# A change to a kernel

A Trainium2 kernel in raw Bass. Each change is traced through the code before it is run; then its result is given, and at the end why.

## The inputs

From the reference program:

~~~python
kernel_name = 'mk_gnn_preln_d2_gnn_r8_7c23f2'
~~~

The reference program's inputs, by name, type and shape:

~~~text
x: float32 [1250, 512]
src: int32 [20000]
dst: int32 [20000]
edge_attr_64: float32 [20000, 64]
L0_gnn_eps: float32 []
L0_gnn_W1: float32 [512, 1024]
L0_gnn_b1: float32 [1024]
L0_gnn_g1: float32 [1024]
L0_gnn_be1: float32 [1024]
L0_gnn_W2: float32 [1024, 512]
L0_gnn_b2: float32 [512]
L0_gnn_g2: float32 [512]
L0_gnn_be2: float32 [512]
L1_gnn_W1: float32 [1088, 512]
L1_gnn_b1: float32 [512]
L1_gnn_W2: float32 [512, 512]
L1_gnn_b2: float32 [512]
L1_gnn_W3: float32 [1024, 512]
L1_gnn_b3: float32 [512]
L1_gnn_W4: float32 [512, 512]
L1_gnn_b4: float32 [512]
L1_gnn_gamma: float32 [512]
L1_gnn_beta: float32 [512]
~~~

## The kernel

This version passes the check below. Parts that the changes do not touch are left out, as marked.

~~~python
from contextlib import ExitStack
import concourse.bass as bass
from concourse import mybir
ALU = mybir.AluOpType
ACT = mybir.ActivationFunctionType
F32 = mybir.dt.float32
F32R = mybir.dt.float32r
F16 = mybir.dt.float16
I16 = mybir.dt.int16
I32 = mybir.dt.int32
AX = mybir.AxisListType
P = 128
NODES, DIM, HID0, EDGE_DIM = 1250, 512, 1024, 64
EDGES = 20000
NT = -(-NODES // P)
NP = NT * P
# ... lines 17 to 20 left out
TILES = -(-EDGES // (GROUP * RING * P)) * GROUP * RING
GROUPS = TILES // GROUP
PAIRS = TILES // 2
# ... lines 24 to 38 left out
SLOT = 3
ASLOT = 3
# ... lines 41 to 54 left out
IDLE_SUMS, IDLE_AG = (2, 9, 0), 8
PW = 2 * P
EDGE_PAIRS = -(-EDGES // PW)
LAST = (EDGE_PAIRS - 1) // 2
EDGE_TILES = -(-EDGES // P)
# ... lines 60 to 66 stand in the diff
assert NODES <= NW <= NP
LN_EPS = BN_EPS = 1e-5
Z_MAX = 20.0
SQ_SCALE = 2.0 ** 33
SQ_BACK = 2.0 ** -66
# ... lines 72 to 80 left out
def gnn_kernel(nc, x, src_cols, dst_cols, dst_rows, edge_attr_t, eps, cols, rows, w01, w02,
               w1, w2, w3, w4, out):
    ctx = ExitStack()
    with ctx:
        place = [nc.sbuf_base + (-nc.sbuf_base) % 64]
        def sb(name, shape, dt=F32, at=None):
            size = 2 if dt in (F16, I16) else 4
            for n in shape[1:]:
                size *= n
            if at is None:
                at = place[0]
                place[0] += size + (-size) % 32
            return nc.alloc_sbuf_tensor_at(name, shape, dt, offset=at), at + size + (-size) % 32
        X, _ = sb("x_nodes", [P, NT, DIM])
        h_at = place[0]
        H, agg_at = sb("h_nodes", [P, NT, DIM])
        AGG, _ = sb("agg_nodes", [P, NT, DIM])
        t1_at = place[0]
        T1, _ = sb("act_t", [P, KD, NP])
        h1t_at = place[0]
        H1T, _ = sb("hidden_t", [P, KH, NP])
        wa_at = place[0]
# ... lines 103 to 106 left out
        W2_HI, _ = sb("w2_hi", [P, KD, DIM], F32R)
        W2_LO, _ = sb("w2_lo", [P, KD, DIM], F32R)
        WE_HI, _ = sb("we_hi", [P, DIM], F32R)
        WE_LO, w2_end = sb("we_lo", [P, DIM], F32R)
        b2_at = place[0]
        B2_R, _ = sb("b2_parts", [P, DIM], F32R)
        ONES_R, _ = sb("ones", [P, P], F32R)
        rows_at = place[0]
        ROWS, _ = sb("rows", [P, 5, DIM])
        IDENT, _ = sb("ident", [P, P])
        SRC, _ = sb("src", [P, TILES], I32)
        DST, _ = sb("dst", [P, TILES], I32)
        REL_G, _ = sb("dst_in_group", [P, TILES])
        FROM_LOW, _ = sb("from_low", [P, GROUPS])
        BELOW_LOW, _ = sb("below_low", [P, GROUPS])
        RANGE, _ = sb("tile_range", [1, R_WORDS * GROUPS], I32)
        MIN_ROW, _ = sb("lowest_row", [1, HALVES * GROUPS], I32)
        ANY, _ = sb("any_more", [1, 2 * HALVES + 1], I32)
        ONEHOT, _ = sb("onehot", [P, 2, 2, P], F32R)
        XHOT_R, _ = sb("onehot_extra_r", [P, 2, P], F32R)
        COLS, _ = sb("cols", [P, NCOLS])
        STATS, _ = sb("stats", [P, NT, 12])
        BSTATS, _ = sb("bn_stats", [P, KH, 6 * BLOCKS])
        MV, _ = sb("bn_mean_var", [P, KH, 2])
        LN_MV, _ = sb("ln_mean_var", [P, NT, 2])
        NBIAS, _ = sb("ln_bias", [P, NT])
        RSTD, _ = sb("rstd", [P, NT])
        TMP, _ = sb("tmp", [P, 5, NT])
        SCALE, _ = sb("bn_scale", [P, KH])
        SHIFT, _ = sb("bn_shift", [P, KH])
        EPS1, _ = sb("eps1", [P, 1])
        CONST, _ = sb("consts", [P, 2])
        PLACE, _ = sb("partition", [P, 1])
        iota_at = place[0]
        IOTA, _ = sb("iota", [P, NP])
# ... lines 142 to 149 stand in the diff
        DST_G, at = sb("dst_groups", [GROUPS, GROUP * P], I32, at=t1_at)
        RNG_G, at = sb("range_groups", [GROUPS, R_WORDS], I32, at=at)
        LOW2, at = sb("lowest_of_half", [GROUPS, HALVES], at=at)
        SPREAD, at = sb("lowest_on_diagonal", [GROUPS, GROUPS, HALVES], at=at)
        HIGH2, at = sb("highest_of_half", [GROUPS, HALVES], at=at)
        SPAN, at = sb("span", [GROUPS, HALVES], at=at)
        PASSED, at = sb("stretches_passed", [GROUPS, HALVES, MORE_MAX], at=at)
        NEG_DW, at = sb("minus_stretches", [P, MORE_MAX + 1], at=at)
# ... lines 158 to 162 left out
        NEG_TILE, at = sb("minus_tiles", [GROUPS, NT - 1], at=at)
        TILES_BELOW, at = sb("tiles_below", [GROUPS, 2, NT - 1], at=at)
        LOWS, at = sb("lowest_of_all", [GROUPS, HALVES * GROUPS], at=at)
        NEAR, at = sb("lowest_near", [GROUPS, 2, HALVES, HALVES * GROUPS], at=at)
        REACHED, at = sb("reached_by", [GROUPS, HALVES], at=at)
        RANGES_I, at = sb("ranges_int", [P, GROUPS, R_WORDS], I32, at=at)
        RANGES, at = sb("ranges", [P, GROUPS, R_WORDS], at=at)
        WINDOW, at = sb("in_window", [P, GROUPS], at=at)
        DSTF, at = sb("dst_f", [P, TILES], at=at)
        NEXT_G, at = sb("in_next_g", [P, TILES], at=at)
        SRC_I, at = sb("src_parts_int", [P, 2, TILES], I32, at=at)
        SRC_F, at = sb("src_parts", [P, 2, TILES], at=at)
        KEY, at = sb("key", [P, TILES], at=at)
        NEG_KEY, at = sb("minus_key", [P, TILES], at=at)
        NEG_LO, at = sb("minus_src_low", [P, TILES], at=at)
        WIDE_KEY, at = sb("wide_key", [P, TILES], at=at)
        REL_MIN, at = sb("dst_from_lowest", [P, TILES], at=at)
        assert at <= h1t_at
        LO_F, HI_F = SRC_F[:, 0, :], SRC_F[:, 1, :]
        COUNTS, at = sb("edge_counts", [P, NT, AW], I16, at=h1t_at)
        A_LO, at = sb("diagonal_lo", [P, ASLOT, P], F32R, at=at)
        LEFT_MAX, at = sb("left_max", [P, NT], at=at)
        FLAG, at = sb("row_has_left", [P, NT], F32R, at=at)
        AHEAD, at = sb("rows_ahead", [P, NT], F32R, at=at)
        SPARE_ROW, at = sb("spare_row", [P, NT], at=at)
        BELOW, at = sb("below", [P, P], F32R, at=at)
        assert at <= h1t_at + 4 * KH * NP
        KHOT, at = sb("key_onehot", [P, SLOT, MADE, KEYS], F16, at=wa_at)
        SHOT, at = sb("src_onehot", [P, SLOT, MADE, P], F16, at=at)
        ABS_D, at = sb("distances", [P, 2, KEYS + P], F16, at=at)
        HOTS_A, at = sb("both_onehots", [P, SLOT, KEYS + P], F16, at=at)
        XKHOT, at = sb("key_onehot_extra", [P, 2, KEYS], F16, at=at)
        XSHOT, at = sb("src_onehot_extra", [P, 2, P], F16, at=at)
        IOTA_H, at = sb("iota_half", [P, KEYS], F16, at=at)
        IOTA_K, at = sb("iota_wide_key", [P, NT, DW], at=at)
        assert at <= w2_end
        LEFT_I, _ = sb("digits_left_int", [P, NT, NP], I16, at=wa_at)
        LEFT, at = sb("digits_left", [P, NT, NP], F16, at=wa_at)
        SPARE_HOT, at = sb("spare_onehot", [P, NT, P], F32R, at=at)
        SPARE_HOT_H, at = sb("spare_onehot_half", [P, NT, P], F16, at=at)
        assert at <= w2_end
        A_HI, at = sb("counts_hi", [P, ASLOT, NP], F32R, at=wb_at)
        DIAG, at = sb("counts_diagonal", [P, 2, P], at=at)
        assert at <= w2_at
        H0_HI, _ = sb("h0_hi", [P, NT, DIM], F32R, at=agg_at)
        H0_LO, _ = sb("h0_lo", [P, NT, DIM], F32R, at=h_at)
        W2_RAW, WE_RAW = AGG[:, 0:KD, :], AGG[:, KD, :]
        W01_LO, _ = sb("w01_lo", [P, KD, HID0], F32R, at=wa_at)
        W01_HI, at = sb("w01_hi", [P, KD, HID0], F32R, at=w2_at)
        assert at <= w2_end
        W02_LO, _ = sb("w02_lo", [P, KH, DIM], F32R, at=wb_at)
        W02_HI, at = sb("w02_hi", [P, KH, DIM], F32R, at=agg_at)
        assert at <= t1_at
        Z0_HI, _ = sb("z0_t_hi", [P, KD, NP], F32R, at=t1_at)
# ... lines 217 to 220 left out
        H1_LO, _ = sb("hidden_lo", [P, KH, NP], F32R, at=h1t_at)
# ... lines 222 to 226 left out
        HT_HI, _ = sb("h_t_hi", [P, KD, NP], F32R, at=t1_at)
        HT_LO, _ = sb("h_t_lo", [P, KD, NP], F32R, at=h1t_at + 4 * KD * NP)
        W1_LO, _ = sb("w1_lo", [P, 2 * KD, DIM], F32R, at=wa_at)
        W1_HI, _ = sb("w1_hi", [P, 2 * KD, DIM], F32R, at=wb_at)
        PST, _ = sb("p_stage", [P, NT, DIM], at=h1t_at)
        EA, at = sb("mish1_work", [P, KD, PW], at=t1_at)
        EB, at = sb("mish2_work", [P, 2, DIM], at=at)
        HF, at = sb("h_full", [P, KD, PW], at=at)
        MSG, at = sb("message", [P, 2, DIM], at=at)
        MSG_HI, at = sb("message_hi", [P, 2, DIM], F32R, at=at)
        assert at <= h1t_at
        GP, at = sb("gather_pq", [P, 2 * SLOTS, DIM], at=h1t_at)
        AT_R, at = sb("edge_attr_parts", [P, SLOTS, PW], F32R, at=at)
        assert at <= h1t_at + 4 * KD * NP
        H_HI, at = sb("h_hi", [P, 2, KD, PW], F32R, at=h1t_at + 4 * KD * NP)
        H_LO, at = sb("h_lo", [P, 2, KD, PW], F32R, at=at)
        MSG_LO, at = sb("message_lo", [P, 2, DIM], F32R, at=at)
        assert at <= h1t_at + 4 * KH * NP
        EARLY_A, at = sb("mish1_work_early", [P, KD, PW], at=agg_at)
        EARLY_F, at = sb("h_full_early", [P, KD, PW], at=at)
        EARLY_HI, at = sb("h_hi_early", [P, KD, PW], F32R, at=at)
        EARLY_LO, at = sb("h_lo_early", [P, KD, PW], F32R, at=at)
# ... lines 249 to 259 left out
        AG_HI, _ = sb("agg_t_hi", [P, KD, NP], F32R, at=h1t_at + 4 * KD * NP)
        AG_LO, at = sb("agg_t_lo", [P, KD, NP], F32R, at=w2_at)
# ... lines 262 to 276 left out
        def u_part(b, o, n=1):
            first = KD * b + o
            return (UP_0, UP_1, UP_2)[first // 6][:, first % 6:first % 6 + n, :]
        BANKS = ctx.enter_context(nc.psum_tensor("banks", [P, 8, 512], F32))
        Z1, SEG, Z2 = BANKS[:, 0:2, :], BANKS[:, 2:4, :], BANKS[:, 4:8, :]
        TR = BANKS[:, 0:4, :]
        Z1v = Z1[:, :, :].rearrange("p b (c e) -> p (b c) e", c=2)
        FINAL_SEG = BANKS[:, 0, :]
        FINAL_WORK, FINAL_MSG = EA[:, 0:2, :], HF[:, 0:2, :]
# ... lines 286 to 292 stand in the diff
        idx_in, small_in, w01_in, w02_in = (sem(n) for n in ("idx_in", "small_in", "w01_in", "w02_in"))
        x_in = [sem(f"x_in{g}") for g in range(LG)]
        split_in, w1_in, w3a_in, w3_in, w4_in = (sem(n) for n in ("split_in", "w1_in", "w3a_in", "w3_in", "w4_in"))
        w3a_hi, w3a_lo, up_moved, rows_used = (sem(n) for n in ("w3a_hi_made", "w3a_lo_made", "up_moved", "rows_used"))
        low_spread, low_sent, any_made, counts_zero = (sem(n) for n in
            ("low_spread", "low_sent", "any_made", "counts_zero"))
        range_out, range_in, ranges_in, range_ready, extremes_made, table_made, table_summed = (sem(n) for n in
            ("range_out", "range_in", "ranges_in", "range_ready", "extremes_made", "table_made", "table_summed"))
        pool_const, dve_const, dve_chain = (sem(n) for n in ("pool_const", "dve_const", "dve_chain"))
        var_ready, std_ready, h_ready = (sem(n) for n in ("var_ready", "std_ready", "h_ready"))
        src_ready, key_ready, src_hot, key_hot, hot_act, distance_made = (sem(n) for n in
            ("src_ready", "key_ready", "src_hot", "key_hot", "hot_act", "distance_made"))
        counted, counts_added, x_added, h0_hi, h0_lo = (sem(n) for n in
            ("counted", "counts_added", "x_added", "h0_hi", "h0_lo"))
        diag_made, a_raw, a_hi, a_lo, z0_part, spare_flags, spare_hot, spare_sent, dve_spare = (sem(n) for n in
            ("diagonal_made", "a_raw_hi_made", "a_hi_made", "a_lo_made", "z0_part", "spare_flags", "spare_hot", "spare_sent", "dve_spare"))
        norm_done, scale_ready, drow_in, r2_moved, rows_in = (sem(n) for n in
            ("norm_done", "scale_ready", "drow_in", "r2_moved", "rows_in"))
        gat1 = [sem(f"gathered1_{j}") for j in range(SLOTS)]
        hot_ready, seg_done, agg_done = sem("hot_ready"), sem("seg_done"), sem("agg_done")
        last_hots = sem("last_hots")
        xhot_ready, xseg_done, xagg_done = sem("xhot_ready"), sem("xseg_done"), sem("xagg_done")
        tr_done = sem("tr_done")
        w3_hi, w3_lo, ag_hi, ag_lo = (sem(n) for n in
            ("w3_hi_made", "w3_lo_made", "ag_hi_made", "ag_lo_made"))
        mm_done, mm_moved = sem("mm_done"), sem("mm_moved")
        bn_ready, bn_applied = sem("bn_ready"), sem("bn_applied")
        w01_hi, w01_lo, w02_hi, w02_lo, w1_hi, w1_lo = (sem(n) for n in
            ("w01_hi_made", "w01_lo_made", "w02_hi_made", "w02_lo_made", "w1_hi_made", "w1_lo_made"))
# ... lines 322 to 329 stand in the diff
            ("z1_done", "a_exp", "a_sq", "a_ln", "a_r", "h_hi", "h_lo"))
        h_full = [sem(f"h_full_{h}") for h in range(2)]
        z2_done, b2_in, b2_first, b2_second = (sem(n) for n in ("z2_done", "b2_row_in", "b2_in_first_tile", "b2_in_second_tile"))
        b_exp, b_sq, b_ln, b_r, msg_full, msg_hi, msg_lo = (sem(n) for n in
            ("b_exp", "b_sq", "b_ln", "b_r", "msg_full", "msg_hi", "msg_lo"))
        u_bias, u_exp, u_cut, u_sq, u_ln, u_r, u_ready = (sem(n) for n in
            ("u_bias", "u_exp", "u_cut", "u_sq", "u_ln", "u_r", "u_ready"))
        w4_hi, w4_lo, u_hi, u_lo = (sem(n) for n in ("w4_hi_made", "w4_lo_made", "u_hi_made", "u_lo_made"))
        y_done, y_moved, gamma_done, log_var, rstd_ready = (sem(n) for n in
            ("y_done", "y_moved", "gamma_done", "log_var", "rstd_ready"))
        y_mean, y_shift, y_gamma = (sem(n) for n in ("y_mean_negated", "y_shift_made", "y_times_gamma"))
        out_ready, out_last, out_stored = (sem(n) for n in ("out_ready", "out_last", "out_stored"))
        block = ctx.enter_context(nc.Block())
        def range_words(row, word, n):
            return RANGE[0:1, bass.ds(R_WORDS * row + word, n)]
        def live(s):
            return not isinstance(s, int) or 0 <= s < EDGE_PAIRS
        def tiles(s):
            return min(2, EDGE_TILES - 2 * s) if isinstance(s, int) else 2
# ... lines 349 to 352 left out
        def after(s, first):
            return not isinstance(s, int) or s >= first
# ... lines 355 to 382 left out
        def _(sp):
# ... lines 384 to 387 left out
                sp.dma_start(X[:, a:b, :], x[a * P:b * P, :].rearrange("(t p) d -> p t d", p=P)).then_inc(x_in[g], 16)
            sp.dma_start(COLS[:, :], cols).then_inc(small_in, 16)
            sp.dma_start(EPS1[:, :], eps.partition_broadcast(P)).then_inc(small_in, 16)
            sp.wait_ge(range_ready, 1)
            sp.dma_start(r_tab[:, :], RNG_G[:, :]).then_inc(range_out, 16)
# ... lines 393 to 426 stand in the diff
            for half in range(2):
                sp.dma_start(WE_RAW[EDGE_DIM * half:EDGE_DIM * (half + 1), :], w1[2 * DIM:, :]).then_inc(split_in, 16)
            for nt in range(NT):
                sp.wait_ge(mm_moved, FREE + MM_PQ + nt + 1)
# ... lines 431 to 440 stand in the diff
                sp.wait_ge(q_moved, nt + 1)
                sp.dma_start(q_tab[nt * P:(nt + 1) * P, :], AGG[:, nt, :]).then_inc(q_stored, 16)
            def further_attributes(s, j):
                sp.wait_ge(z1_done, s - SLOTS + 1)
                attributes(s, j)
            sp.wait_ge(mm_done, MM_U)
            with sp.Fori(1, 1 + KD) as i:
                for j in range(SLOTS):
                    further_attributes(SLOTS * i + j, j)
                sp.dma_start(WB[:, bass.ds(i - 1, 1), :].rearrange("p o n -> p (o n)"),
                             w3[bass.ds(DIM + (i - 1) * P, P), :]).then_inc(w3_in, 16)
            with sp.Fori(1 + KD, EDGE_PAIRS // SLOTS) as i:
                for j in range(SLOTS):
                    further_attributes(SLOTS * i + j, j)
            for s in range(EDGE_PAIRS // SLOTS * SLOTS, EDGE_PAIRS):
                further_attributes(s, s % SLOTS)
# ... lines 457 to 467 left out
        def _(pool):
# ... lines 469 to 492 left out
            def table(ins):
                steps[0] += 1
                ins.then_inc(table_made, 1)
            def lowest_and_highest():
                pool.wait_ge(extremes_made, 2)
                table(nc.gpsimd.tensor_copy(RNG_G[:, R_MIN:R_MIN + HALVES], LOW2[:, :]))
                table(nc.gpsimd.tensor_scalar(ENDS[:, 0:1], LOW2[:, 0:1], LOW2[:, 1:2], None, ALU.min))
                table(nc.gpsimd.tensor_scalar(ENDS[:, 1:2], HIGH2[:, 0:1], HIGH2[:, 1:2], None, ALU.max))
                table(nc.gpsimd.tensor_tensor(SPAN[:, :], HIGH2[:, :], LOW2[:, :], ALU.subtract))
                pairs = [GROUPS, HALVES, HALVES * GROUPS]
                table(nc.gpsimd.tensor_tensor(NEAR[:, 0, :, :], LOWS[:, :].rearrange("g (o k) -> g o k", o=1).broadcast_to(pairs),
                                              LOW2[:, :].rearrange("g (h o) -> g h o", o=1).broadcast_to(pairs), ALU.subtract))
            def stretches():
                pool.wait_ge(table_made, steps[0])
                table(nc.gpsimd.tensor_tensor(WIDTH[:, :], ENDS[:, 1:2], ENDS[:, 0:1], ALU.subtract))
                for h in range(HALVES):
                    table(nc.gpsimd.tensor_scalar(PASSED[:, h, :], NEG_DW[0:GROUPS, 1:MORE_MAX + 1], SPAN[:, h:h + 1], 0.0, ALU.add, ALU.is_ge))
                for k in range(2):
                    table(nc.gpsimd.tensor_scalar(TILES_BELOW[:, k, :], NEG_TILE[:, :], ENDS[:, k:k + 1], 0.0, ALU.add, ALU.is_ge))
                table(nc.gpsimd.tensor_scalar(NEAR[:, 1, :, :], NEAR[:, 0, :, :], 0.0, None, ALU.is_le))
            def first_tiles():
                pool.wait_ge(table_made, steps[0])
                table(nc.gpsimd.tensor_scalar(MULTI[:, :], WIDTH[:, :], float(P), None, ALU.is_ge))
                table(nc.gpsimd.tensor_scalar(ONE_TILE[:, :], WIDTH[:, :], float(P), None, ALU.is_lt))
                table(nc.gpsimd.tensor_scalar(NEXT[:, :], ENDS[:, 0:1], float((NT - 1) * P), None, ALU.is_lt))
                table(nc.gpsimd.tensor_scalar(NEAR[:, 0, :, :], NEAR[:, 0, :, :], -float(DW), None, ALU.is_gt))
            def further_tiles():
                pool.wait_ge(table_made, steps[0])
                table(nc.gpsimd.tensor_scalar(NEXT[:, :], NEXT[:, :], 2.0, -1.0, ALU.mult, ALU.add))
                table(nc.gpsimd.tensor_tensor(NEAR[:, 0, :, :], NEAR[:, 0, :, :], NEAR[:, 1, :, :], ALU.mult))
                assert steps[0] == TABLES_SUMMED, steps
            def ranges_of_groups():
                pool.wait_ge(table_summed, 3)
                table(nc.gpsimd.tensor_copy(RNG_G[:, R_LOW:R_LOW + 1], TILE_OF[:, 0:1]))
                table(nc.gpsimd.tensor_tensor(EXTRA[:, :], TILE_OF[:, 1:2], TILE_OF[:, 0:1], ALU.subtract))
                table(nc.gpsimd.tensor_scalar(WRAP[:, :], TILE_OF[:, 0:1], -float(P), ENDS[:, 0:1], ALU.mult, ALU.add))
                table(nc.gpsimd.tensor_scalar(RNG_G[:, R_NEXT:R_NEXT + 1], NEXT[:, :], TILE_OF[:, 0:1], None, ALU.add))
                table(nc.gpsimd.tensor_copy(RNG_G[:, R_MORE:R_MORE + HALVES], SPAN[:, :]))
                table(nc.gpsimd.tensor_scalar(RNG_G[:, R_MANY:R_MANY + HALVES], REACHED[:, :], float(MANY), None, ALU.is_gt))
            def tables_ready():
                pool.wait_ge(table_made, steps[0])
                table(nc.gpsimd.tensor_scalar(RNG_G[:, R_EXTRA:R_EXTRA + 1], EXTRA[:, :], MULTI[:, :], None, ALU.mult))
                table(nc.gpsimd.tensor_scalar(RNG_G[:, R_WRAP:R_WRAP + 1], WRAP[:, :], ONE_TILE[:, :], None, ALU.mult))
# ... lines 536 to 542 left out
            for n in range(GROUPS):
# ... lines 544 to 550 left out
                if n == TABLES_AT + 2 * TABLES_STEP:
                    first_tiles()
                if n == TABLES_AT + 3 * TABLES_STEP:
                    further_tiles()
                if n == SUMS_AT + SLOT + 1:
# ... lines 556 to 561 stand in the diff
                for nt in range(NT):
                    if done:
# ... lines 564 to 569 stand in the diff
                nc.gpsimd.tensor_copy(W02_HI[:, k, :], WB[:, k, :]).then_inc(w02_hi, 1)
            for k in range(KH):
# ... lines 572 to 587 stand in the diff
                nc.gpsimd.tensor_tensor(W1_LO[:, k, :], WA[:, k, :], W1_HI[:, k, :].bitcast(F32), ALU.subtract).then_inc(w1_lo, 1)
            pool.wait_ge(idx_in, 32)
            def gather_p(s):
                j = s % SLOTS
                if s >= SLOTS:
                    pool.wait_ge(z1_done, s - SLOTS + 1)
                for k in range(tiles(s)):
                    nc.gpsimd.indirect_dma_start(
                        GP[:, 2 * j + k, :], None, p_tab[:, :],
                        bass.IndirectOffsetOnAxis(ap=SRC[:, 2 * s + k:2 * s + k + 1], axis=0)).then_inc(gat1[j], 16)
            def gather_q(s):
                j = s % SLOTS
                pool.wait_ge(gat1[j], 64 * (s // SLOTS) + 16 * tiles(s))
                for k in range(tiles(s)):
                    nc.gpsimd.indirect_dma_start(
                        GP[:, 2 * j + k, :], None, q_tab[:, :],
                        bass.IndirectOffsetOnAxis(ap=DST[:, 2 * s + k:2 * s + k + 1], axis=0),
                        compute_op=ALU.add).then_inc(gat1[j], 16)
            pool.wait_ge(p_stored, TABLE_STORED)
            for s in range(SLOTS):
# ... lines 608 to 611 left out
            for k in range(KD):
                pool.wait_ge(w3a_hi, k + 1)
                nc.gpsimd.tensor_tensor(W3A_LO[:, k, :], WA[:, k, :], W3A_HI[:, k, :].bitcast(F32), ALU.subtract).then_inc(w3a_lo, 1)
            pool.wait_ge(q_stored, TABLE_STORED)
            for s in range(SLOTS - 1):
                gather_q(s)
            def w3_piece(n):
                return slice(None), n * W3_PIECE // DIM, slice(n * W3_PIECE % DIM, n * W3_PIECE % DIM + W3_PIECE)
# ... lines 620 to 623 left out
            def w3_low(n):
                at = w3_piece(n)
                pool.wait_ge(w3_hi, n + 1)
                nc.gpsimd.tensor_tensor(W3B_LO[at[0], at[1], at[2]], WB[at[0], at[1], at[2]],
                                        W3B_HI[at[0], at[1], at[2]].bitcast(F32), ALU.subtract).then_inc(w3_lo, 1)
            for s in range(SLOTS, EDGE_PAIRS):
                gather_p(s)
                gather_q(s - 1)
                if s == SLOTS + 1:
# ... lines 633 to 650 left out
            for k in range(KD):
                nc.gpsimd.tensor_tensor(W4_LO[:, k, :], W4[:, k, :], W4_HI[:, k, :].bitcast(F32), ALU.subtract).then_inc(w4_lo, 1)
            def u_high(n):
                b, q = n // UPAIRS, n % UPAIRS
                at = (slice(2 * q, 2 * q + 2), slice(b * BW, (b + 1) * BW))
# ... lines 656 to 668 left out
        def _(pe):
            extras = pe.alloc_register("pe_extras")
            pe.reg_mov(extras, 1)
            more = pe.alloc_register("pe_more")
# ... lines 673 to 682 left out
            def extra_tiles(more_tiles, bank, hots, rows):
                with pe.If(more_tiles > 0):
                    with pe.Fori(0, more_tiles) as _:
# ... lines 686 to 688 left out
                        segment_sum(bank, hots, rows).then_inc(xseg_done, 1)
# ... lines 690 to 697 left out
            def count_group(n, g):
# ... lines 699 to 710 left out
                count_edges(2 * g if joined else 2 * g + 1, (SHOT[:, g, 2, :], HOTS_A[:, g, KEYS:]),
                            (KHOT[:, g, 2, :], HOTS_A[:, g, 0:KEYS]), first=not joined).then_inc(counted, 1)
# ... lines 713 to 728 left out
            with pe.If(any_more > 0):
# ... lines 730 to 736 left out
                for c in range(NT):
                    first, last = c == 0, c == NT - 1
# ... lines 739 to 759 left out
            for w, parts in enumerate(Z0_PARTS):
                for c in range(NT):
# ... lines 762 to 764 left out
                    high, low = A_HI[:, m % ASLOT, :], A_LO[:, m % ASLOT, :]
# ... lines 766 to 776 left out
                    for part in order:
                        if w == 1 and c == 0 and part[1] in (3, 4):
                            pe.wait_ge(z0_lo, part[1] - 2)
# ... lines 780 to 810 left out
            def product_t(base, weights, acts, kn, on, ready, count, between=None):
# ... lines 812 to 818 left out
                for k in range(kn):
                    pe.wait_ge(ready, count(k))
# ... lines 821 to 874 left out
            def z1(s, slot, gathered, loaded):
                pe.wait_ge(gat1[slot], gathered)
                for b in range(2):
                    if after(s, 1):
                        pe.wait_ge(h_full[b], s)
                    for c in (2 * b, 2 * b + 1):
                        for k in range(tiles(s)):
                            pe.matmul(Z1v[:, c, k * P:(k + 1) * P], GP[:, 2 * slot + k, c * P:(c + 1) * P],
                                      IDENT[:, :], is_transpose=True, skip_group_check=True,
                                      start=(c == 2 * b and k == 0), stop=False)
                    if b == 0:
                        pe.wait_ge(attr_in[slot], loaded)
                    for c in (2 * b, 2 * b + 1):
                        for w in (WE_HI, WE_LO):
                            mm = pe.matmul(Z1v[:, c, 0:P * tiles(s)], w[:, c * P:(c + 1) * P], AT_R[:, slot, 0:P * tiles(s)],
                                           skip_group_check=True, start=False, stop=(w is WE_LO and c == 2 * b + 1))
                mm.then_inc(z1_done, 1)
            def z2(s, j, k):
                at, e = Z2[:, 2 * j + k, :], slice(k * P, (k + 1) * P)
# ... lines 894 to 908 left out
                if k == tiles(s) - 1:
                    mm.then_inc(z2_done, 1)
            MSG_ROWS = [m[:, k, :] for k in range(2) for m in (MSG_HI, MSG_LO)]
            FINAL_ROWS = [m.rearrange("p c e -> p (c e)") for m in (FINAL_HI, FINAL_LO)]
            def segment1(s, j, last):
# ... lines 914 to 920 left out
                bank, rows = (FINAL_SEG, FINAL_ROWS) if final else (SEG[:, 0, :], MSG_ROWS)
                for n, row in enumerate(rows):
                    hot = FINAL_HOT if final else ONEHOT[:, j, n // 2, :]
                    mm = pe.matmul(bank, hot, row, start=(j == 0 and n == 0), stop=(last and n == len(rows) - 1))
                mm.then_inc(seg_done, 1)
            def extras1(more_tiles, s):
                final = isinstance(s, int) and s == FINAL
                extra_tiles(more_tiles, SEG[:, 1, :], [XHOT_R[:, k, :] for k in range(tiles(s)) for _ in range(2)],
                            FINAL_ROWS if final else MSG_ROWS)
            def edge_step(s, slot, gathered, loaded, group):
                j = slot % 2
                if live(s - 4):
                    more_tiles = load_extra(group)
                if live(s):
                    z1(s, slot, gathered, loaded)
                if live(s - 2) and tiles(s - 2) == 2:
                    z2(s - 2, j, 1)
                if live(s - 4):
                    segment1(s - 4, j, j == 1 or isinstance(s, int) and s - 4 == EDGE_PAIRS - 1)
                if live(s - 1):
                    z2(s - 1, 1 - j, 0)
                if live(s - 4):
                    extras1(more_tiles, s - 4)
            pe.wait_ge(w3a_lo, KD)
            pe.wait_ge(mm_moved, FREE + MM_PQ + NT)
            for b in range(BLOCKS):
                for o in range(KD):
                    n = KD * b + o
                    if n == 2:
                        pe.wait_ge(q_moved, NT)
                    if n >= 4:
                        pe.wait_ge(up_moved, n - 3)
# ... lines 953 to 967 stand in the diff
            pe.wait_ge(agg_done, SUMS1 + EDGE_GROUPS)
            def y_product(nt):
                if nt >= 4:
                    pe.wait_ge(y_moved, nt - 3)
                nodes = slice(nt * P, min((nt + 1) * P, NW))
# ... lines 973 to 1004 left out
        def _(act):
            def move_hi_node(target, nt, base, done, scale=1.0):
                act.wait_ge(tr_done, base + nt + 1)
                nc.scalar.mul(target[:, :, nt * P:(nt + 1) * P],
                              TR[:, (base + nt) % 4, :].rearrange("p (c e) -> p c e", c=KD), scale).then_inc(done, 1)
# ... lines 1010 to 1066 left out
            def counts_high(m):
# ... lines 1068 to 1070 left out
                for first, end in ((512, NP), (0, 512)) if m == 0 else ((0, NP),):
                    nc.scalar.copy(A_HI[:, m % ASLOT, first:end], COUNTS[:, c, first:end]).then_inc(a_raw, 1)
# ... lines 1073 to 1149 left out
            def exp1(s):
# ... lines 1151 to 1153 left out
                nc.scalar.activation(z1_work(s)[:, :, 0:P * tiles(s)], Z1v[:, :, 0:P * tiles(s)], ACT.Exp).then_inc(a_exp, 1)
            def sq1(s):
                act.wait_ge(a_exp, s + 1)
                nc.scalar.activation(z1_work(s)[:, :, 0:P * tiles(s)], z1_work(s)[:, :, 0:P * tiles(s)], ACT.Square, bias=SQ_SCALE, scale=SQ_SCALE).then_inc(a_sq, 1)
            def log1(s):
                act.wait_ge(a_sq, s + 1)
                nc.scalar.activation(z1_work(s)[:, :, 0:P * tiles(s)], z1_work(s)[:, :, 0:P * tiles(s)], ACT.Ln, bias=1.0, scale=SQ_BACK).then_inc(a_ln, 1)
            def inv1(s):
                act.wait_ge(a_ln, s + 1)
                nc.scalar.activation(z1_work(s)[:, :, 0:P * tiles(s)], z1_work(s)[:, :, 0:P * tiles(s)], ACT.Exp, scale=-1.0).then_inc(a_r, 1)
# ... lines 1164 to 1182 left out
            def b2_second_tile(s, j):
                nc.scalar.copy(Z2[:, 2 * j + 1, :], B2_ROW[:, 0, :]).then_inc(b2_second, 1)
            def edge_step(s, j):
                if live(s):
                    exp1(s)
                    sq1(s)
                    log1(s)
                if live(s - 2):
                    exp2(s - 2, j)
                if live(s):
                    inv1(s)
                if live(s - 2):
                    sq2(s - 2)
                if after(s, 3) and live(s - 1) and tiles(s - 1) == 2:
                    b2_second_tile(s - 1, 1 - j)
                if live(s - 2):
                    log2(s - 2)
                if live(s - 2):
                    inv2(s - 2)
# ... lines 1202 to 1275 left out
        def _(dve):
# ... lines 1277 to 1293 left out
            def ln_scale(g, count, groups=LN_GROUPS):
                a, b = groups[g]
                dve.wait_ge(std_ready, count + g + 1)
# ... lines 1297 to 1299 left out
            def batch_norm(source, on, gamma, beta, base, var, between=None, behind_last=None):
                for o in range(on):
                    c = slice(o, o + 1)
                    for b, (first, end) in enumerate(BN_PIECES):
                        dve.wait_ge(mm_moved, FREE + base + BLOCKS * o + b + 1)
                        nc.vector.bn_stats(BSTATS[:, o, 6 * b:6 * b + 6], source[:, o, first:end]).then_inc(dve_chain, 1)
# ... lines 1306 to 1317 left out
                    nc.vector.tensor_tensor(SHIFT[:, c], COLS[:, beta + o:beta + o + 1], TMP[:, 1, c], ALU.subtract).then_inc(bn_ready, 1)
            def move_lo_node(target, high, nt, base, high_made, done, scale=1.0):
                dve.wait_ge(high_made, nt + 1)
                at = slice(nt * P, (nt + 1) * P)
                nc.vector.scalar_tensor_tensor(target[:, :, at], TR[:, (base + nt) % 4, :].rearrange("p (c e) -> p c e", c=KD),
                                               scale, high[:, :, at].bitcast(F32), ALU.mult, ALU.subtract).then_inc(done, 1)
# ... lines 1324 to 1336 left out
            def add_sums(n, row, bank):
                next_tile = dve.snap(range_regs[n][R_NEXT], min_val=0, max_val=NT - 1)
                for nt, where in ((low_tile(n), FROM_LOW), (next_tile, BELOW_LOW)):
                    at = node_tile(nt)
                    ins = nc.vector.scalar_tensor_tensor(at, bank, where[:, bass.ds(row, 1)], at, ALU.mult, ALU.add)
                return ins
            def sums_extra(n, rel, tile, hots, bank, added):
                past = dve.snap(range_regs[n][R_EXTRA], min_val=0, max_val=NT - 1)
                with dve.If(past > 0):
                    low = low_tile(n)
# ... lines 1347 to 1364 left out
            for n, (start, count) in enumerate(((mm_moved, FREE),
                                                (xhot_ready, 1), (xseg_done, 1), (xagg_done, 1))):
                nc.vector.memset(TMP[:, 0, n:n + 1], 0.0).then_inc(start, count)
# ... lines 1368 to 1422 left out
            def counts_more(n, half):
                past = dve.snap(range_regs[0][HALVES + half], min_val=0, max_val=MORE_MAX)
                with dve.If(past > 0):
                    low = dve.snap(range_regs[0][half], min_val=0, max_val=NP - 1)
                    with dve.Fori(0, past) as k:
                        dve.reg_mov(past_low, low + DW * k + DW)
                        first = dve.snap(past_low, min_val=0, max_val=NP - 1)
# ... lines 1430 to 1440 left out
                        nc.vector.tensor_tensor(counts_at(first), counts_at(first), counted_in(XBANK), ALU.add).then_inc(xagg_done, 1)
# ... lines 1442 to 1444 left out
            def add_half(n, half):
# ... lines 1446 to 1448 left out
                first = dve.snap(range_regs[g][half], min_val=0, max_val=NP - 1)
                nc.vector.tensor_tensor(counts_at(first), counts_at(first), counted_in(2 * g + half), ALU.add).then_inc(counts_added, HALVES // parts_of(n))
# ... lines 1451 to 1454 left out
            def add_between_hots(n):
                dve.wait_ge(counted, n + 1)
                add_half(n, 0)
                first = key_one(n + 2, 0)
                if parts_of(n) > 1:
                    add_half(n, 1)
                if n + 2 == GROUPS - 1:
                    first.then_inc(key_hot, 1)
# ... lines 1463 to 1466 left out
            def spare_rows():
                made = [0]
                def spare_link(ins):
                    made[0] += 1
                    ins.then_inc(dve_spare, 1)
                    dve.wait_ge(dve_spare, made[0])
                wait_extras()
                spare_link(nc.vector.memset(AHEAD[:, :].bitcast(F32), 0.0))
                for n in range(MORE_AT, GROUPS):
                    load_stretch(n % SLOT, n)
                    dve.wait_ge(counted, n + 1)
                    for half in range(parts_of(n)):
                        first = dve.snap(range_regs[n % SLOT][half], min_val=0, max_val=NP - 1)
# ... lines 1480 to 1504 left out
            def split_h0(nt):
                dve.wait_ge(h_ready, nt + 1)
                dve.wait_ge(h0_hi, nt + 1)
                nc.vector.tensor_tensor(H0_LO[:, nt, :], H[:, nt, :], H0_HI[:, nt, :].bitcast(F32), ALU.subtract).then_inc(h0_lo, 1)
# ... lines 1509 to 1573 left out
            def diagonal_low(m):
# ... lines 1575 to 1579 left out
                nc.vector.tensor_tensor(A_LO[:, m % ASLOT, :], DIAG[:, m % 2, :], A_HI[:, m % ASLOT, at].bitcast(F32), ALU.subtract).then_inc(a_lo, 1)
# ... lines 1581 to 1584 left out
            def move_z0(w, n, done):
                f, bank, col, node, size = Z0_PARTS[w][n]
                dve.wait_ge(z0_hi, done + (n == 2))
                nc.vector.tensor_tensor(z0_low(f)[:, node:node + size], BANKS[:, bank, col:col + size],
                                        Z0_HI[:, f, node:node + size].bitcast(F32), ALU.subtract).then_inc(z0_lo, 1)
# ... lines 1590 to 1609 left out
            for m in range(len(SPLIT_STEPS), NT + 2):
                counts_step(m)
                if W01_AT <= m < W01_AT + KD:
                    c = m - W01_AT
                    dve.wait_ge(w01_hi, c + 1)
                    nc.vector.tensor_tensor(W01_LO[:, c, :], WA0[:, c, :], W01_HI[:, c, :].bitcast(F32), ALU.subtract).then_inc(w01_lo, 1)
# ... lines 1616 to 1622 left out
            def hidden_low(k):
                dve.wait_ge(h1_hi, k + 1)
                nc.vector.tensor_tensor(H1_LO[:, k, 0:NW], H1T[:, k, 0:NW], hidden_hi(k)[:, 0:NW].bitcast(F32), ALU.subtract).then_inc(h1_lo, 1)
# ... lines 1626 to 1683 left out
            nc.vector.tensor_tensor(W2_LO[:, 0:2, :], W2_RAW[:, 0:2, :], W2_HI[:, 0:2, :].bitcast(F32), ALU.subtract).then_inc(dve_chain, 1)
            low_ht(6, 7)
            nc.vector.tensor_tensor(W2_LO[:, 2:4, :], W2_RAW[:, 2:4, :], W2_HI[:, 2:4, :].bitcast(F32), ALU.subtract).then_inc(dve_chain, 1)
            low_ht(7, 8)
            nc.vector.tensor_tensor(WE_LO[:, :], WE_RAW, WE_HI[:, :].bitcast(F32), ALU.subtract).then_inc(dve_chain, 1)
            low_ht(8, 9)
            nc.vector.tensor_tensor(B2_R[32:33, :], ROWS[32:33, ROW_B2, :], B2_R[32:33, :].bitcast(F32), ALU.subtract).then_inc(dve_chain, 1)
# ... lines 1691 to 1708 left out
            def hi1(s, j):
# ... lines 1710 to 1715 left out
                nc.vector.tensor_copy(h_high(s, j)[:, :, 0:P * tiles(s)], h_full_of(s)[:, :, 0:P * tiles(s)]).then_inc(h_hi, 1)
            def lo1(s, j):
                dve.wait_ge(h_hi, s + 1)
                nc.vector.tensor_tensor(h_low(s, j)[:, :, 0:P * tiles(s)], h_full_of(s)[:, :, 0:P * tiles(s)],
                                        h_high(s, j)[:, :, 0:P * tiles(s)].bitcast(F32), ALU.subtract).then_inc(h_lo, 1)
# ... lines 1721 to 1727 left out
            def b2_first_tile(s, j):
                dve.wait_ge(msg_full, s - 1)
                nc.vector.tensor_copy(Z2[:, 2 * j, :], B2_ROW[:, 0, :]).then_inc(b2_first, 1)
# ... lines 1731 to 1735 left out
            def lo2(s):
                dve.wait_ge(msg_hi, s + 1)
                nc.vector.tensor_tensor(MSG_LO[:, :, :], MSG[:, :, :], MSG_HI[:, :, :].bitcast(F32), ALU.subtract).then_inc(msg_lo, 1)
# ... lines 1739 to 1751 left out
            def edge_step(s, j, i):
                if live(s):
                    for h in range(2):
                        full1(s, h)
                if live(s - 3):
                    hi2(s - 3)
                if live(s):
                    hi1(s, j)
                if live(s - 3):
                    lo2(s - 3)
                if live(s - 2):
                    message(s - 2, j)
                if live(s - 2):
                    hots1(s - 2, j)
                    if live(s):
                        b2_first_tile(s, j)
                if live(s):
                    lo1(s, j)
                if live(s - 3):
                    sums1(s - 3, i - 2 + j, j == 0)
                if live(s - 2) and j == 0:
                    load_range(0, i - 1)
# ... lines 1774 to 1795 left out
            nc.vector.tensor_tensor(FINAL_LO, FINAL_MSG, FINAL_HI.bitcast(F32), ALU.subtract).then_inc(msg_lo, 1)
# ... lines 1797 to 1821 left out
            def u_low(n):
                o, nodes = u_at(n)
                dve.wait_ge(u_hi, n + 1)
                nc.vector.tensor_tensor(U_LO[:, o, nodes], UT[:, o, nodes], U_HI[:, o, nodes].bitcast(F32), ALU.subtract).then_inc(u_lo, 1)
# ... lines 1826 to 1836 left out
            def y_gamma_last(nt):
                dve.wait_ge(var_ready, VAR_LN3 + nt + 1)
                nc.vector.scalar_tensor_tensor(H[:, nt, :], H[:, nt, :], LN_MV[:, nt, 0:1], ROWS[:, ROW_GAMMA, :],
                                               ALU.subtract, ALU.mult).then_inc(gamma_done, 1)
# ... lines 1841 to 1871 left out
def kernel(**inputs):
# ... lines 1873 to 1886 left out
    rows = ["L1_gnn_b1", "L1_gnn_b2", "L1_gnn_beta", "L1_gnn_b4", "L1_gnn_gamma"]
# ... lines 1888 to 1909 left out
~~~

## The check

Each version is built for the chip and then run in the instruction-level simulator with its race detector on. The run must end, and the outputs must be finite and agree with the reference within bounds. A version can fail by a data race, a semaphore race, a deadlock, NaN or inf, wrong values, a read of memory that it has not written, or a refusal by the build. The simulator fills memory that was never written with NaN and refuses most reads of bytes that still belong to an earlier tile.

## Change 1, to the kernel above

~~~diff
--- before.py
+++ after.py
@@ -60,7 +60,7 @@
 FINAL = EDGE_PAIRS - 1
 assert EDGE_TILES == 2 * FINAL + 1 and FINAL % 2 == 0
 SLOTS = 4
-ATTR_BREAK = 20
+ATTR_STEPS, ATTR_FIRST, ATTR_SECOND = PAIRS // 4, 6, 14
 BLOCKS = 4
 BW = -(-NODES // (2 * BLOCKS)) * 2
 NW = BLOCKS * BW
@@ -142,8 +142,8 @@
         XWORK_0, _ = sb("mish3_work_0", [P, 2, BW], at=iota_at)
         XWORK_1, _ = sb("mish3_work_1", [P, 2, BW], at=b2_at)
         XWORK = (XWORK_0[:, :, :], XWORK_1[:, :, :])
-        AT_RAW, _ = sb("edge_attr", [P, 2, PW])
-        B2_ROW, _ = sb("b2_row", [P, 1, DIM], at=place[0] - 4 * 2 * PW)
+        AT_RAW, _ = sb("edge_attr", [P, 2, 2, PW])
+        B2_ROW, _ = sb("b2_row", [P, 1, DIM], at=place[0] - 4 * 4 * PW)
         AT_HI, _ = sb("edge_attr_hi", [P, 2, PW], F32R)
         AT_LO, _ = sb("edge_attr_lo", [P, 2, PW], F32R)
         assert place[0] <= nc.sbuf_usable_end
@@ -286,7 +286,7 @@
         FINAL_HI, FINAL_LO, FINAL_HOT = H_HI[:, 1, 0:2, :], H_LO[:, 1, 0:2, :], H_LO[:, 1, 2, 0:P]
         p_tab = nc.dram_tensor("p_table", [NP, DIM], F32)
         q_tab = nc.dram_tensor("q_table", [NP, DIM], F32)
-        at_tab = nc.dram_tensor("attr_parts", [PAIRS, P, PW], F32)
+        at_tabs = [nc.dram_tensor(f"attr_{n}", [PAIRS, EDGE_DIM, PW], F32) for n in ("high", "low")]
         r_tab = nc.dram_tensor("range_table", [GROUPS, R_WORDS], I32)
         def sem(name):
             return ctx.enter_context(nc.semaphore(name))
@@ -322,8 +322,8 @@
         z0_hi, z0_lo, h1_hi, h1_lo, ht_hi, ht_lo = (sem(n) for n in
             ("z0_hi_made", "z0_lo_made", "h1_hi_made", "h1_lo_made", "ht_hi_made", "ht_lo_made"))
         q_moved, p_stored, q_stored = sem("q_moved"), sem("p_stored"), sem("q_stored")
-        attr_raw = [sem(f"attr_raw{j}") for j in range(2)]
-        attr_stored = [sem(f"attr_stored{j}") for j in range(2)]
+        attr_raw = [sem(f"attr_raw_in{j}") for j in range(2)]
+        attr_stored = [[sem(f"attr_{n}_stored{j}") for j in range(2)] for n in ("high", "low")]
         attr_in = [sem(f"attr_in{j}") for j in range(SLOTS)]
         attr_hi, attr_lo = sem("attr_hi"), sem("attr_lo")
         z1_done, a_exp, a_sq, a_ln, a_r, h_hi, h_lo = (sem(n) for n in
@@ -393,34 +393,39 @@
             sp.wait_ge(range_out, 16)
             sp.dma_start(RANGES_I[:, :, :], r_tab[:, :].partition_broadcast(P)).then_inc(ranges_in, 16)
             sp.dma_start(RANGE[0:1, :], r_tab.rearrange("(o s) j -> o (s j)", o=1)).then_inc(range_in, 16)
+            def two_pairs(table, n, count):
+                return table[bass.ds(2 * n, 2 * count), :, :].rearrange("(q o) p e -> (o p) q e", o=2)
+            def load_raw(m, j):
+                sp.dma_start(AT_RAW[:, j, :, :], two_pairs(edge_attr_t, 2 * m, 2)).then_inc(attr_raw[j], 16)
+            def store_parts(n, j):
+                for made, part, table, stored in ((attr_hi, AT_HI, at_tabs[0], attr_stored[0]), (attr_lo, AT_LO, at_tabs[1], attr_stored[1])):
+                    sp.wait_ge(made, n + 1)
+                    sp.dma_start(two_pairs(table, n, 1), part[:, j:j + 1, :].bitcast(F32)).then_inc(stored[j], 16)
+            def split_step(m, j, more=True):
+                for k in range(2):
+                    store_parts(2 * m + k, k)
+                if more:
+                    load_raw(m + 2, j)
+            def split_steps(first, end):
+                with sp.Fori(first // 2, end // 2) as i:
+                    for j in range(2):
+                        split_step(2 * i + j, j)
             sp.wait_ge(counts_added, HALVES * GROUPS)
             for c in range(KD):
                 sp.dma_start(WA0[:, c, :], w01[c * P:(c + 1) * P, :]).then_inc(w01_in, 16)
+            for j in range(2):
+                load_raw(j, j)
+            split_steps(0, ATTR_FIRST)
             sp.wait_ge(z0_part, 2 * NT)
             for c in range(KD):
                 sp.dma_start(WB[:, 2 * c:2 * c + 2, :], w02[2 * c * P:2 * (c + 1) * P, :].rearrange("(k p) n -> p k n", p=P)).then_inc(w02_in, 16)
-            def load_raw(n, j):
-                sp.dma_start(AT_RAW[:, j, :], edge_attr_t[bass.ds(2 * n, 2), :, :].rearrange("o p e -> (o p) e")).then_inc(attr_raw[j], 16)
-            def store_parts(n, j):
-                for done, part, rows in ((attr_hi, AT_HI, slice(0, EDGE_DIM)), (attr_lo, AT_LO, slice(EDGE_DIM, P))):
-                    sp.wait_ge(done, n + 1)
-                    for k in range(2):
-                        sp.dma_start(at_tab[bass.ds(2 * n + k, 1), rows, :].rearrange("o p e -> (o p) e"),
-                                     part[EDGE_DIM * k:EDGE_DIM * (k + 1), j, :].bitcast(F32)).then_inc(attr_stored[j], 16)
-            def split_pairs(first, end):
-                with sp.Fori(first // 2, end // 2) as i:
-                    for j in range(2):
-                        store_parts(2 * i + j, j)
-                        load_raw(2 * i + 2 + j, j)
-            for j in range(2):
-                load_raw(j, j)
-            split_pairs(0, ATTR_BREAK)
+            split_steps(ATTR_FIRST, ATTR_SECOND)
             sp.wait_ge(mm_done, MM_2)
             sp.dma_start(ROWS[:, :, :], rows.partition_broadcast(P)).then_inc(rows_in, 16)
             sp.dma_start(WA[:, :, :], w1[0:2 * DIM, :].rearrange("(k p) n -> p k n", p=P)).then_inc(w1_in, 16)
-            split_pairs(ATTR_BREAK, PAIRS // 2 - 2)
+            split_steps(ATTR_SECOND, ATTR_STEPS - 2)
             for j in range(2):
-                store_parts(PAIRS // 2 - 2 + j, j)
+                split_step(ATTR_STEPS - 2 + j, j, more=False)
             sp.dma_start(B2_ROW[:, :, :], rows[ROW_B2:ROW_B2 + 1, :].partition_broadcast(P)).then_inc(b2_in, 16)
             sp.wait_ge(mm_done, MM_PQ)
             sp.dma_start(W2_RAW, w2.rearrange("(k p) n -> p k n", p=P)).then_inc(split_in, 16)
@@ -431,10 +436,13 @@
                 sp.dma_start(p_tab[nt * P:(nt + 1) * P, :], PST[:, nt, :]).then_inc(p_stored, 16)
             sp.dma_start(WA[:, 0:KD, :], w3[0:DIM, :].rearrange("(k p) n -> p k n", p=P)).then_inc(w3a_in, 16)
             sp.wait_ge(p_stored, TABLE_STORED)
-            for j in range(2):
-                sp.wait_ge(attr_stored[j], 16 * PAIRS)
+            for stored in attr_stored:
+                for j in range(2):
+                    sp.wait_ge(stored[j], 16 * ATTR_STEPS)
             def attributes(s, j):
-                sp.dma_start(AT_R[:, j, :].bitcast(F32), at_tab[bass.ds(s, 1), :, :].rearrange("o p e -> (o p) e")).then_inc(attr_in[j], 16)
+                for rows, table in ((slice(0, EDGE_DIM), at_tabs[0]), (slice(EDGE_DIM, P), at_tabs[1])):
+                    sp.dma_start(AT_R[rows, j, :].bitcast(F32),
+                                 table[bass.ds(s, 1), :, :].rearrange("o p e -> (o p) e")).then_inc(attr_in[j], 16)
             for s in range(SLOTS):
                 attributes(s, s)
             for nt in range(NT):
@@ -556,6 +564,20 @@
                     ranges_of_groups()
                 if n == SUMS_AT + SLOT + 1 + TABLES_STEP:
                     tables_ready()
+            def attr_parts(first, end):
+                for m in range(first, end):
+                    pool.wait_ge(attr_raw[m % 2], 16 * (m // 2 + 1))
+                    for k in range(2):
+                        if m > 0:
+                            pool.wait_ge(attr_stored[0][k], 16 * m)
+                            pool.wait_ge(attr_lo, 2 * m + k - 1)
+                        nc.gpsimd.tensor_copy(AT_HI[:, k, :], AT_RAW[:, m % 2, k, :]).then_inc(attr_hi, 1)
+                    for k in range(2):
+                        pool.wait_ge(attr_hi, 2 * m + k + 1)
+                        if m > 0:
+                            pool.wait_ge(attr_stored[1][k], 16 * m)
+                        nc.gpsimd.tensor_tensor(AT_LO[:, k, :], AT_RAW[:, m % 2, k, :], AT_HI[:, k, :].bitcast(F32),
+                                                ALU.subtract).then_inc(attr_lo, 1)
             pool.wait_ge(counts_added, HALVES * GROUPS)
             pool.wait_ge(h0_hi, NT)
             for done, part in enumerate((H0_HI, H0_LO)):
@@ -564,6 +586,7 @@
                         pool.wait_ge(x_added, 16 * NT)
                         pool.wait_ge(h0_lo, NT)
                     nc.gpsimd.dma_start(X[:, nt, :], part[:, nt, :].bitcast(F32), accum_op=ALU.add).then_inc(x_added, 16)
+            attr_parts(0, ATTR_FIRST)
             pool.wait_ge(x_added, 32 * NT)
             pool.wait_ge(w02_in, 16 * KD)
             for k in range(KH):
@@ -572,16 +595,7 @@
                 pool.wait_ge(w02_hi, k + 1)
                 nc.gpsimd.tensor_tensor(W02_LO[:, k, :], WB[:, k, :], W02_HI[:, k, :].bitcast(F32), ALU.subtract).then_inc(w02_lo, 1)
             nc.gpsimd.memset(T1[:, :, NW:NP], 0.0).then_inc(pool_const, 1)
-            def attr_parts(n):
-                j = n % 2
-                pool.wait_ge(attr_raw[j], 16 * (n // 2 + 1))
-                if n >= 2:
-                    pool.wait_ge(attr_stored[j], 64 * (n // 2))
-                nc.gpsimd.tensor_copy(AT_HI[:, j, :], AT_RAW[:, j, :]).then_inc(attr_hi, 1)
-                pool.wait_ge(attr_hi, n + 1)
-                nc.gpsimd.tensor_tensor(AT_LO[:, j, :], AT_RAW[:, j, :], AT_HI[:, j, :].bitcast(F32), ALU.subtract).then_inc(attr_lo, 1)
-            for n in range(PAIRS // 2):
-                attr_parts(n)
+            attr_parts(ATTR_FIRST, ATTR_STEPS)
             pool.wait_ge(bn_ready, KH + KD)
             for k in range(2 * KD):
                 pool.wait_ge(w1_hi, k + 1)
@@ -953,15 +967,15 @@
                     u_terms(Z2[:, n % 4, 0:BW], W3A_HI, W3A_LO, HT_HI, HT_LO, o, b)
                     if n in Z1_BEHIND:
                         s = Z1_BEHIND.index(n)
-                        z1(s, s, 64, 16)
+                        z1(s, s, 64, 32)
             z2(0, 0, 0)
             for s in range(2, SLOTS):
-                edge_step(s, s, 64, 16, None)
+                edge_step(s, s, 64, 32, None)
             with pe.Fori(1, EDGE_PAIRS // SLOTS) as i:
                 for j in range(SLOTS):
-                    edge_step(SLOTS * i + j, j, 64 * (i + 1), 16 * (i + 1), 2 * i + (j - 4) // 2)
+                    edge_step(SLOTS * i + j, j, 64 * (i + 1), 32 * (i + 1), 2 * i + (j - 4) // 2)
             for s in range(EDGE_PAIRS - EDGE_PAIRS % SLOTS, EDGE_PAIRS + 4):
-                edge_step(s, s % SLOTS, 64 * (s // SLOTS) + 32 * tiles(s), 16 * (s // SLOTS + 1), (s - 4) // 2)
+                edge_step(s, s % SLOTS, 64 * (s // SLOTS) + 32 * tiles(s), 32 * (s // SLOTS + 1), (s - 4) // 2)
             idle_products(1, IDLE_AG)
             extra_sums = pe.snap(extras)
             pe.wait_ge(xagg_done, extra_sums)
~~~

### Trace

1. The hunks in order.
- `ATTR_STEPS, ATTR_FIRST, ATTR_SECOND = PAIRS // 4, 6, 14` replaces `ATTR_BREAK`.
- AT_RAW grows to `[P, 2, 2, PW]`, and B2_ROW's offset becomes `place[0] - 4 * 4 * PW`.
- `at_tab` is split into two DRAM tables of `[PAIRS, EDGE_DIM, PW]`.
- `attr_stored` becomes four semaphores, and `attr_raw` is renamed.
- On SP, new helpers appear, and splitting starts before the `z0_part` wait, in ranges 0-6, 6-14, 14-18 and 18-20.
- The final waits become `16 * ATTR_STEPS`, and `attributes` issues two half-partition DMAs.
- On Pool, `attr_parts(first, end)` runs 0-6 before the W02 work and 6-20 after it.
- On PE, the loaded counts change from 16 to 32 per trip.

2. Constants. PW = 256 and EDGE_PAIRS = 79. EDGE_TILES = 157, so FINAL = 78. GROUP and RING are left out. The group index `2 * i + (j - 4) // 2` implies two pairs, four tiles, per group. RING 2 or 4 both give TILES = 160, GROUPS = 40, PAIRS = 80. Then ATTR_STEPS = 20. The Fori ranges are (0,3), (3,7) and (7,9), followed by static steps 18 and 19. All breaks are even and no step is skipped.

3. Does the space still suffice? In bytes per partition:
- X, H, AGG and T1 take 4 * 20480 and H1T takes 40960, together 122880.
- WA and WB (declared in lines left out; uses imply 8 x 512 fp32) take 32768, W2 parts 16384, WE parts 4096. The running total is 176128.
- B2_R 2048, ONES 512, ROWS 10240 and IDENT 512 make 13312. SRC, DST and REL_G add 1920, FROM_LOW and BELOW_LOW 320.
- The visible range words are ten, so RANGE takes 1600. MIN_ROW and ANY take 352, both one-hots 3072.
- STATS and BSTATS take 1248, MV to PLACE about 608. COLS is about 160 (NCOLS left out). IOTA takes 5120.
- AT_RAW 4096, AT_HI 2048 and AT_LO 2048 make 8192.

The tail sums to roughly 35900 and the whole to about 212100. The Trainium skill's SBUF page gives about 208 KiB usable, which is 212992. About 900 bytes remain before `sbuf_base` and the unseen NCOLS. It fits on this estimate, though narrowly; the guard is `assert place[0] <= nc.sbuf_usable_end`.

4. B2_ROW: is it still inside AT_RAW? AT_RAW is 4 * 2 * 2 * 256 = 4096 bytes, a multiple of 32, and the offset subtracts 4096. B2_ROW takes the first 2048. Its DMA follows `split_step(19, 1, more=False)`, which waits `attr_lo` >= 40, the last read of AT_RAW. The last load, m = 19, was consumed before that through `attr_raw[1]`. The overlay is ordered.

5. Layout. `two_pairs(edge_attr_t, 2 * m, 2)` takes rows 4m to 4m+3. With o = 2, partition 64o + p of slice q holds attribute p of pair 4m + 2q + o. The strides of o (64 * 256) and p (256) merge. Pool writes AT_HI[:, k] from AT_RAW[:, m % 2, k], so n = 2m + k holds pairs 2n and 2n+1. `two_pairs(table, n, 1)` writes exactly those with shape [128, 1, 256], matching `part[:, j:j + 1, :]`. For m = 19, k = 1, n = 39 and pairs 78 and 79 are written. The largest dynamic load is m + 2 = 19, rows 76 to 79, in bounds. SBUF partitions come only from dim 0.

6. AT_RAW reuse. Pool's step m waits `attr_raw[m % 2]` >= 16 * (m // 2 + 1): m = 0 needs 16, m = 7 needs 64, m = 19 needs 160. Slot j receives ten loads. SP issues `load_raw(m + 2, j)` after `attr_lo` >= 2m + 2 and `attr_hi` >= 2m + 2, so all four readers of that slot have finished. Step m + 2's load begins only after step m's has landed, so two DMAs never fill one count together.

7. AT_HI reuse. At m = 1, k = 0, Pool waits `attr_stored[0][0]` >= 16 and `attr_lo` >= 1, the step-0 subtraction that read slot 0. For k = 1 it waits `attr_lo` >= 2, the second subtraction. At m = 19 the waits are 304 and 37 or 38, the numbers of the step-18 subtractions. The GPSIMD page's warning about unordered cores is met by explicit waits, and the partitions match as well.

8. AT_LO reuse. The write waits `attr_hi` >= 2m + k + 1, the copy of this slot, and for m > 0 `attr_stored[1][k]` >= 16m, the previous store of this slot. A further store on that semaphore needs a later Pool write, so only one increment of 16 is outstanding on each. Four separate semaphores remove the mixing of high and low stores.

9. Does SP's order deadlock against Pool within a step? Pool makes hi0, hi1, lo0, lo1. SP stores hi0, lo0, hi1, lo1. Storing lo0 needs Pool past hi1 of step m, whose waits concern only step m - 1 stores, all issued already, and Pool's own step m - 1 subtractions. Step m + 1's data was loaded two steps ahead. No cycle.

10. Does the early start create a cycle? SP now passes `z0_part` only after step 5 is stored. Pool reaches `attr_parts(0, ATTR_FIRST)` after `counts_added`, `h0_hi`, `h0_lo` and the first `x_added`. The w01 loads precede the raw loads, so nothing printed in that chain needs a later SP load. Then Pool waits `x_added` (its own DMAs) and `w02_in`, which SP issues after `z0_part`. No Pool work for the z0 product appears after the moved steps. The z0 code is partly left out, but its printed inputs A_HI and A_LO come from other engines.

11. Second block. SP's steps 6 to 13 precede `mm_done` MM_2, and Pool does them right after W02_LO and the T1 memset, needing no later event. Steps 14 to 19 follow on SP after w1 is issued; Pool waits `bn_ready` only after all twenty. The memset keeps its position after `w02_in`.

12. Reading the tables. Stores per semaphore are 20, giving 320 = `16 * ATTR_STEPS`. SP waits all four before `attributes`, so DRAM reads follow landed writes. AT_R rows 0-63 take high parts and 64-127 low parts, as the old table had. Each s adds 32. For s = 0 to 3 PE waits 32; trip i waits 32 * (i + 1); s = 76 to 78 wait 640, and slot 0 has 20 loads. A reload waits `z1_done`, and that product had already waited for the full count of both DMAs, so no partial completion is counted.

13. Legality. Pool copies and subtracts in SBUF only, and both DMA sides are fp32 through bitcast. Two semaphores are added. The new DRAM names do not collide with printed ones.

14. Weighing. The riskiest new access is Pool overwriting AT_HI[:, k, :] while its store or subtraction may still read; `pool.wait_ge(attr_stored[0][k], 16 * m)` and `pool.wait_ge(attr_lo, 2 * m + k - 1)` close it. The remaining doubt is the thin SBUF margin with unseen NCOLS and base. No printed line leads to a failure, so the forecast is a pass.

Verdict before the run: it passes the check (chance of passing: 88 in 100).

### Result

The version passed the check. It also gave the right result on a Trainium2 chip.

## Why change 1 passed

A near version failed with a data race:

~~~text
RaceCondition: Single-core race (core 0)
WRITE(edge_attr_hi_92) without proper synchronization with prior op READ(edge_attr_hi_92) which is Pool instruction #151, but this WRITE is only synchronized with Pool instructions through #150.
Prior Instruction I-933 :  PL TensorTensor wait:S[attr_hi]>=1 out=[dt.float32r@edge_attr_lo_93_set:[[512, 128], [1, 256]]] in=[dt.float32@edge_attr_90_set:[[1024, 128], [1, 256]], dt.float32@edge_attr_hi_92_set:[[512, 128], [1, 256]]] op=AluOpType.subtract  update:S[attr_lo]++1
[cut]
~~~

From that version to this one:

~~~diff
--- before.py
+++ after.py
@@ -571,4 +571,5 @@
                         if m > 0:
                             pool.wait_ge(attr_stored[0][k], 16 * m)
+                            pool.wait_ge(attr_lo, 2 * m + k - 1)
                         nc.gpsimd.tensor_copy(AT_HI[:, k, :], AT_RAW[:, m % 2, k, :]).then_inc(attr_hi, 1)
                     for k in range(2):
~~~

The easiest place to break was the reuse of AT_HI. In step m + 1 Pool copies new values into `AT_HI[:, k, :]`, and two readers of the old values must be done. The store is covered by `pool.wait_ge(attr_stored[0][k], 16 * m)`. That store waits only for `attr_hi`, so it proves nothing about the subtraction that also reads `AT_HI[:, k, :]`. The added `pool.wait_ge(attr_lo, 2 * m + k - 1)` covers it: for m = 1, k = 0 it asks for 1, the increment of step 0's first subtraction; for k = 1 it asks for 2.

The near version differs only by that line. Its message names the earlier reader: Pool #151, a TensorTensor subtract with `wait:S[attr_hi]>=1`, which is step 0's first subtraction. The write it names is to `edge_attr_hi`, likely the copy at m = 1, k = 0, ordered only through Pool #150. The rule, from the message, is that Pool program order alone does not order two Pool instructions. The GPSIMD page asks for a semaphore wait where a Pool instruction reads partitions that a different core wrote in the preceding Pool instruction. Here both operands start at partition 0 and span 128, so whether the missing wait harms a chip was not run.

The removed code, which also had two AT_HI slots, had no such wait before its copy, but its `attr_stored[j]` count of 64 per round also contained the low part's stores, which follow the subtraction.

The trace in hindsight. The forecast was right. Step 7 decided it: it gave both waits before the copy, with 1 and 2 at m = 1 and 37 and 38 at m = 19, and these recount correctly. Step 8 closed the AT_LO side.

Step 3 is false in one item: "MV to PLACE about 608". With 32-byte rounding these ten tensors take 64 + 96 + 64 + 64 + 224 + 32 * 5 = 672 bytes. The total then is about 212096, so the closing margin of about 900 bytes stands.

Step 3 also rested on left-out lines for WA, WB and NCOLS and on the unseen value of the base, step 2 on GROUP and RING, and step 10 on the unprinted z0 code. The result settles that the memory fits and that the early start does not deadlock.

To carry over. When one completion count that covered several readers of a buffer is split into one per reader, list every reader again and check that each overwrite waits for all of them, including a compute instruction on the writing Pool engine itself.
